# Wider OR-search of the adjacency stages on VectorE, and block 0 of each following propagation pass multiplied early on TensorE

A Trainium2 kernel in raw Bass, reviewed for correctness before it was run.

## The reference

~~~python
import numpy as np
import jax
import jax.numpy as jnp
def _softmax(x, axis=-1):
    return jax.nn.softmax(x, axis=axis)
def _gelu(x):
    return jax.nn.gelu(x, approximate=True)
def _silu(x):
    return jax.nn.silu(x)
def _sigmoid(x):
    return jax.nn.sigmoid(x)
def _layernorm(x, axis=-1, eps=1e-05):
    m = jnp.mean(x, axis=axis, keepdims=True)
    v = jnp.var(x, axis=axis, keepdims=True)
    return (x - m) / jnp.sqrt(v + eps)
def _scatter_add(tgt, idx, src, axis=0):
    return tgt.at[idx].add(src)
def _segment_sum(src, seg, n):
    return jax.ops.segment_sum(src, seg, n)
kernel_name = 'mk_gnn_resnorm_d2_gnn_r16_8ba629'
def setup_inputs(seed: int=0):
    np.random.seed(seed)
    _w = jnp.asarray
    def _rec_inputs():
        import jax
        import jax.numpy as jnp
        _gk = jax.random.key(seed)
        x = -0.000202 + 1 * jax.random.normal(jax.random.fold_in(_gk, 1), (6250, 64), jnp.float32)
        src = jax.random.randint(jax.random.fold_in(_gk, 2), (200000,), 0, 6250, jnp.int32)
        dst = jnp.minimum((6250 * jax.random.uniform(jax.random.fold_in(_gk, 3), (200000,)) ** 2.0).astype(jnp.int32), 99999)
        _o = jnp.argsort(dst, stable=True)
        src = src[_o]
        dst = dst[_o]
        edge_attr_16 = 6.40344e-05 + 1.00026 * jax.random.normal(jax.random.fold_in(_gk, 12), (200000, 16), jnp.float32)
        return (x, src, dst, edge_attr_16)
    x, src, dst, edge_attr_16 = _rec_inputs()
    def _L0_gnn_setup():
        import jax, jax.numpy as jnp
        import numpy as np
        N_NODES = 6250
        N_EDGES = 80000
        D_IN = 64
        D_HID = 128
        D_OUT = 64
        def sage_conv(x, src, dst, W_l, b_l, W_r, n_nodes):
            msg = x[src]
            agg = jax.ops.segment_sum(msg, dst, num_segments=n_nodes)
            cnt = jax.ops.segment_sum(jnp.ones((src.shape[0], 1), x.dtype), dst, num_segments=n_nodes)
            mean = agg / jnp.maximum(cnt, 1.0)
            return mean @ W_l.T + b_l + x @ W_r.T
        key = jax.random.key(seed)
        ks = jax.random.split(key, 8)
        x = jax.random.normal(ks[0], (N_NODES, D_IN), dtype=jnp.float32)
        edge_index = jax.random.randint(ks[1], (2, N_EDGES), 0, N_NODES, dtype=jnp.int64)
        s = 0.05
        W_l1 = jax.random.normal(ks[2], (D_HID, D_IN), dtype=jnp.float32) * s
        b_l1 = jnp.zeros((D_HID,), dtype=jnp.float32)
        W_r1 = jax.random.normal(ks[3], (D_HID, D_IN), dtype=jnp.float32) * s
        W_l2 = jax.random.normal(ks[4], (D_OUT, D_HID), dtype=jnp.float32) * s
        b_l2 = jnp.zeros((D_OUT,), dtype=jnp.float32)
        W_r2 = jax.random.normal(ks[5], (D_OUT, D_HID), dtype=jnp.float32) * s
        return {'x': x, 'edge_index': edge_index, 'W_l1': W_l1, 'b_l1': b_l1, 'W_r1': W_r1, 'W_l2': W_l2, 'b_l2': b_l2, 'W_r2': W_r2}
    _L0_gnn_all = _L0_gnn_setup()
    _L0_gnn_in = {k: v for k, v in _L0_gnn_all.items() if k in ('W_l1', 'b_l1', 'W_r1', 'W_l2', 'b_l2', 'W_r2')}
    del _L0_gnn_all
    def _L1_gnn_setup():
        import jax, jax.numpy as jnp
        import numpy as np
        N, E, IN, H, EC = (3125, 50000, 64, 64, 16)
        CAT = 2 * IN + EC
        def _mp_layer(x, src_f, dst_f, ea_f, W, b):
            n = x.shape[0]
            m = jnp.concatenate([x[dst_f], x[src_f], ea_f], axis=1) @ W.T + b
            agg = jax.ops.segment_sum(m, dst_f, num_segments=n)
            return jax.nn.relu(agg)
        def _batchnorm(x, gamma, beta, eps=1e-05):
            mu = x.mean(axis=0)
            var = x.var(axis=0)
            return (x - mu) * jax.lax.rsqrt(var + eps) * gamma + beta
        key = jax.random.key(seed)
        ks = jax.random.split(key, 8)
        s = 1.0 / np.sqrt(CAT)
        return {'x': jax.random.normal(ks[0], (N, IN), jnp.float32), 'edge_src': jax.random.randint(ks[1], (E,), 0, N, jnp.int32), 'edge_dst': jax.random.randint(ks[2], (E,), 0, N, jnp.int32), 'edge_attr': jax.random.normal(ks[3], (E, EC), jnp.float32), 'W0': jax.random.normal(ks[4], (H, CAT), jnp.float32) * s, 'b0': jnp.zeros((H,), jnp.float32), 'W1': jax.random.normal(ks[5], (H, CAT), jnp.float32) * s, 'b1': jnp.zeros((H,), jnp.float32), 'W2': jax.random.normal(ks[6], (H, CAT), jnp.float32) * s, 'b2': jnp.zeros((H,), jnp.float32), 'g0': jnp.ones((H,), jnp.float32), 'be0': jnp.zeros((H,), jnp.float32), 'g1': jnp.ones((H,), jnp.float32), 'be1': jnp.zeros((H,), jnp.float32)}
    _L1_gnn_all = _L1_gnn_setup()
    _L1_gnn_in = {k: v for k, v in _L1_gnn_all.items() if k in ('W0', 'b0', 'W1', 'b1', 'W2', 'b2', 'g0', 'be0', 'g1', 'be1')}
    del _L1_gnn_all
    return {'x': x, 'src': src, 'dst': dst, 'edge_attr_16': edge_attr_16, 'L0_gnn_W_l1': _L0_gnn_in['W_l1'], 'L0_gnn_b_l1': _L0_gnn_in['b_l1'], 'L0_gnn_W_r1': _L0_gnn_in['W_r1'], 'L0_gnn_W_l2': _L0_gnn_in['W_l2'], 'L0_gnn_b_l2': _L0_gnn_in['b_l2'], 'L0_gnn_W_r2': _L0_gnn_in['W_r2'], 'L1_gnn_W0': _L1_gnn_in['W0'], 'L1_gnn_b0': _L1_gnn_in['b0'], 'L1_gnn_W1': _L1_gnn_in['W1'], 'L1_gnn_b1': _L1_gnn_in['b1'], 'L1_gnn_W2': _L1_gnn_in['W2'], 'L1_gnn_b2': _L1_gnn_in['b2'], 'L1_gnn_g0': _L1_gnn_in['g0'], 'L1_gnn_be0': _L1_gnn_in['be0'], 'L1_gnn_g1': _L1_gnn_in['g1'], 'L1_gnn_be1': _L1_gnn_in['be1']}
def reference(x, src, dst, edge_attr_16, L0_gnn_W_l1, L0_gnn_b_l1, L0_gnn_W_r1, L0_gnn_W_l2, L0_gnn_b_l2, L0_gnn_W_r2, L1_gnn_W0, L1_gnn_b0, L1_gnn_W1, L1_gnn_b1, L1_gnn_W2, L1_gnn_b2, L1_gnn_g0, L1_gnn_be0, L1_gnn_g1, L1_gnn_be1):
    import jax
    import jax.numpy as jnp
    def _L0_gnn_ref(x, edge_index, W_l1, b_l1, W_r1, W_l2, b_l2, W_r2):
        import jax, jax.numpy as jnp
        import numpy as np
        N_NODES = 6250
        N_EDGES = 80000
        D_IN = 64
        D_HID = 128
        D_OUT = 64
        def sage_conv(x, src, dst, W_l, b_l, W_r, n_nodes):
            msg = x[src]
            agg = jax.ops.segment_sum(msg, dst, num_segments=n_nodes)
            cnt = jax.ops.segment_sum(jnp.ones((src.shape[0], 1), x.dtype), dst, num_segments=n_nodes)
            mean = agg / jnp.maximum(cnt, 1.0)
            return mean @ W_l.T + b_l + x @ W_r.T
        src, dst = (edge_index[0], edge_index[1])
        n = x.shape[0]
        h = sage_conv(x, src, dst, W_l1, b_l1, W_r1, n)
        h = jax.nn.relu(h)
        out = sage_conv(h, src, dst, W_l2, b_l2, W_r2, n)
        return out
    def _L1_gnn_ref(x, edge_src, edge_dst, edge_attr, W0, b0, W1, b1, W2, b2, g0, be0, g1, be1):
        import jax, jax.numpy as jnp
        import numpy as np
        N, E, IN, H, EC = (3125, 50000, 64, 64, 16)
        CAT = 2 * IN + EC
        def _mp_layer(x, src_f, dst_f, ea_f, W, b):
            n = x.shape[0]
            m = jnp.concatenate([x[dst_f], x[src_f], ea_f], axis=1) @ W.T + b
            agg = jax.ops.segment_sum(m, dst_f, num_segments=n)
            return jax.nn.relu(agg)
        def _batchnorm(x, gamma, beta, eps=1e-05):
            mu = x.mean(axis=0)
            var = x.var(axis=0)
            return (x - mu) * jax.lax.rsqrt(var + eps) * gamma + beta
        n = x.shape[0]
        loop = jnp.arange(n, dtype=edge_src.dtype)
        src_f = jnp.concatenate([edge_src, loop])
        dst_f = jnp.concatenate([edge_dst, loop])
        ea_f = jnp.concatenate([edge_attr, jnp.ones((n, edge_attr.shape[1]), edge_attr.dtype)], axis=0)
        h = _mp_layer(x, src_f, dst_f, ea_f, W0, b0)
        h = jax.nn.relu(_batchnorm(h, g0, be0))
        h = _mp_layer(h, src_f, dst_f, ea_f, W1, b1)
        h = jax.nn.relu(_batchnorm(h, g1, be1))
        h = _mp_layer(h, src_f, dst_f, ea_f, W2, b2)
        return h
    edge_index = jnp.stack([src, dst])
    x = _layernorm(x + _L0_gnn_ref(x, edge_index, L0_gnn_W_l1, L0_gnn_b_l1, L0_gnn_W_r1, L0_gnn_W_l2, L0_gnn_b_l2, L0_gnn_W_r2), axis=-1)
    x = _layernorm(x + _L1_gnn_ref(x, src, dst, edge_attr_16, L1_gnn_W0, L1_gnn_b0, L1_gnn_W1, L1_gnn_b1, L1_gnn_W2, L1_gnn_b2, L1_gnn_g0, L1_gnn_be0, L1_gnn_g1, L1_gnn_be1), axis=-1)
    return x
_drawn_inputs = setup_inputs
def setup_inputs(seed=0):
    import zlib
    import numpy as np
    out = dict(_drawn_inputs(seed))
    spreads = {'L0_gnn_b_l1': (0.0, 0.1),
     'L0_gnn_b_l2': (0.0, 0.1),
     'L1_gnn_b0': (0.0, 0.1),
     'L1_gnn_b1': (0.0, 0.1),
     'L1_gnn_b2': (0.0, 0.1),
     'L1_gnn_g0': (1.0, 0.2),
     'L1_gnn_be0': (0.0, 0.1),
     'L1_gnn_g1': (1.0, 0.2),
     'L1_gnn_be1': (0.0, 0.1)}
    factors = {}
    for name, (base, spread) in spreads.items():
        noise = np.random.default_rng([zlib.crc32(name.encode()), seed]).standard_normal(out[name].shape)
        drawn = base * np.exp(spread * noise) if base else spread * noise
        out[name] = jnp.asarray(drawn.astype(out[name].dtype))
    for name, factor in factors.items():
        out[name] = (out[name] * factor).astype(out[name].dtype)
    return out
~~~

## The kernel before

This version passed the check below.

Parts that the change does not touch are left out, as marked.

~~~python
import math
from contextlib import ExitStack
import concourse.bass as bass
from concourse import mybir
N = 6250
E = 200000
NT = 49
NP = NT * 128
D = 8
NW = 782
W1 = D * NT
SW = 256
NST = 25
LASTW = NW * D - 24 * SW
TAIL = N - 48 * 128
LO = 2048.0
CS = 1 / 8
EPS = 1e-5
Z = 4.5
SLOTS = []
for _w in range(NW):
    _n = E * (math.sqrt(min((_w + 1) * D, N) / N) - math.sqrt(_w * D / N))
    SLOTS.append(math.ceil((_n + Z * math.sqrt(_n)) / 128))
FIRST = [sum(SLOTS[:w]) for w in range(NW + 1)]
NS = FIRST[NW]
TS = -(-NS // 128)
NSP = TS * 128
BAND = {}
# ... lines 29 to 34 left out
BS = 16
QUEUE = [[], []]
PLACE = {}
# ... lines 38 to 42 left out
COL = [0, -(-NW // BS) * BS]
BATCHES = sorted((QUEUE[_q][_b], _q, _b // BS) for _q in range(2) for _b in range(0, len(QUEUE[_q]), BS))
TURN = {(_q, _b): _i for _i, (_k, _q, _b) in enumerate(BATCHES)}
WT = -(-NW // 128)
WIN = [0] * NSP
# ... lines 48 to 50 left out
XT = NW // 128
SPREAD = [(t, kt) for t in range(XT, TS) for kt in sorted({w // 128 for w in WIN[t * 128:(t + 1) * 128]})]
assert COL[1] + -(-len(QUEUE[1]) // BS) * BS <= TS * 128
EP = -(-(E + 128 * max(SLOTS)) // 128) * 128
RW = 250
NR = E // RW
GS = 64
NG = -(-NS // GS)
RB = 3
NB = 13
NA = 0
f32, f16, f8, i32, u8, u16 = mybir.dt.float32, mybir.dt.float16, mybir.dt.float8e4, mybir.dt.int32, mybir.dt.uint8, mybir.dt.uint16
ALU = mybir.AluOpType
ACT = mybir.ActivationFunctionType
AX = mybir.AxisListType
def stage_width(s):
    return SW if s < NST - 1 else LASTW
def blk(b):
    return 512 if b < NB - 1 else LASTW
def scratch(x):
    return x[:].rearrange("p a b -> p (a b)").bitcast(f32).rearrange("p (a b) -> p a b", b=64)
def gnn(nc, ins, out):
    ctx = ExitStack()
    with ctx:
        def sb(name, shape, dt=f32):
            return ctx.enter_context(nc.sbuf_tensor(name, shape, dt))
        def sem(name):
            return ctx.enter_context(nc.semaphore(name))
        m = {
            "adj": nc.dram_tensor("adj", [NST, 128, NT * SW], f8, kind="Internal").ap(),
            "ea_sum": nc.dram_tensor("ea_sum", [33, NP], f32, kind="Internal").ap(),
            "edges": nc.dram_tensor("edges", [EP], i32, kind="Internal").ap(),
            "ends": nc.dram_tensor("ends", [NR], i32, kind="Internal").ap(),
            "y_d": nc.dram_tensor("y_d", [NP, 64], f32, kind="Internal").ap(),
            "agg": nc.dram_tensor("agg", [64, NB * 512], f32, kind="Internal").ap(),
            "rc_d": nc.dram_tensor("rc_d", [NW * D], f32, kind="Internal").ap(),
            "starts": nc.dram_tensor("starts", [WT * 128], i32, kind="Internal").ap(),
# ... lines 88 to 107 left out
def build(nc, ins, m):
    ctx = ExitStack()
    with ctx:
        def sb(name, shape, dt=f32):
            return ctx.enter_context(nc.sbuf_tensor(name, shape, dt))
        def ps(name, shape, dt=f32):
            return ctx.enter_context(nc.psum_tensor(name, shape, dt))
        def sem(name):
            return ctx.enter_context(nc.semaphore(name))
# ... lines 117 to 122 left out
        PW = [ps(f"PW{i}", [128, 2, 512]) for i in range(3)]
        PA = [ps(f"PA{i}", [33, 512]) for i in range(2)]
        prepare(nc, ins, m, keyT, loT, dstT, iotak, startr, PW, PA)
        NARROW = max(b - a for a, b in (BAND[k] for k in QUEUE[1])) * NT
        oh_key = [[sb("ohk0", [128, BS // 4, W1, 4], f16)[:],
                   m["Xop"][1][:].rearrange("p a b -> p (a b)").rearrange("p (g v s) -> p g v s", v=W1, s=4)],
                  [sb(f"ohn{i}", [128, BS // 4, NARROW, 4], f16)[:] for i in range(2)]]
        oh_lo = sb("oh_lo", [128, 4, BS // 4, 128, 4], f16)
        oh_dst = sb("oh_dst", [128, 4, BS // 4, D, 4], f16)
        eaf = sb("eaf", [128, 3, GS, 16])
        ead = sb("ead", [128, 2, GS, 16])
        ea16 = sb("ea16", [128, 3, GS, 33], f16)
        stage = sb("stage", [128, 2, NT * SW], f8)
        eas = sb("eas", [33, 2, SW])
        big = sb("big", [128, NA * NST + 1])
        bits = sb("bits", [128, NT * SW // 8], u16)
        junk = sb("junk", [128, NT * SW // 4], f8)
        orr = sb("orr", [128, 2])
        fl = sb("fl", [1, 4])
        s_el = [sem(f"s_el{i}") for i in range(3)]
        s_ep = [sem(f"s_ep{i}") for i in range(3)]
        s_hi = sem("s_hi")
        s_df = sem("s_df")
        s_cv = sem("s_cv")
        s_one = sem("s_one")
        s_big = sem("s_big")
        s_bits = sem("s_bits")
        s_oh = sem("s_oh")
        s_pe = sem("s_pe")
        s_wev = sem("s_wev")
        s_eas = sem("s_eas")
        s_st = [sem(f"s_st{i}") for i in range(2)]
        s_eo = [sem(f"s_eo{i}") for i in range(2)]
        s_fv = sem("s_fv")
        s_fp = sem("s_fp")
# ... lines 158 to 192 left out
                if g >= 2:
                    g_.wait_ge(s_cv, g - 1)
                nc.gpsimd.tensor_tensor(ead[:, g % 2, 0:n, :], eaf[:, g % 3, 0:n, :], ea16[:, g % 3, 0:n, 0:16],
                                        ALU.subtract).then_inc(s_df, 1)
        @block.vector
        def _(v):
            nc.vector.memset(bits[:], 0).then_inc(s_bits, 1)
            def search(st):
                v.wait_ge(s_wev, last_pair(st))
                n = NT * stage_width(st) // 4
                for i in range(NA, 4):
                    v.wait_ge(s_bits, (4 - NA) * st + i - NA + 1)
                    nc.vector.tensor_tensor(bits[:, 0:n // 2], bits[:, 0:n // 2],
                                            stage[:, st % 2, i * n:(i + 1) * n].bitcast(u16),
                                            ALU.bitwise_or).then_inc(s_bits, 1)
            st = 0
            for i, (k, q, b) in enumerate(BATCHES):
                while FIRST[2 * last_pair(st)] + 4 * BS <= k:
                    search(st)
                    st += 1
                slots = QUEUE[q][b * BS:(b + 1) * BS]
# ... lines 214 to 218 left out
                for n, table, out in ((128, loT, oh_lo[:, r]), (D, dstT, oh_dst[:, r]),
                                      (width, keyT, oh_key[q][b % 2][:, :, 0:width, :])):
                    shape = [128, BS // 4, n, 4]
                    last = nc.vector.tensor_tensor(
                        out, iotak[:, 0:n, :].rearrange("p (o v) s -> p o v s", o=1).broadcast_to(shape),
                        table[:, c:c + BS].rearrange("p (g o s) -> p g o s", o=1, s=4).broadcast_to(shape),
                        ALU.is_equal)
                last.then_inc(s_oh, 1)
            v.wait_ge(m["s_w"], 16 * 17)
            nc.vector.tensor_scalar(m["wl1"][:], m["wl1"][:], m["scl"][:, 0:1], None, ALU.mult)
            for i in range(3):
                nc.vector.tensor_scalar(m["ws"][i][:], m["ws"][i][:], m["scl"][:, 0:1], None, ALU.mult)
                nc.vector.tensor_scalar(m["wc"][i][:], m["wc"][i][:], m["scl"][0:97, 1:2], None, ALU.mult)
            nc.vector.tensor_tensor(m["R"][:], m["R"][:],
                                    m["b2"][:].rearrange("p (o f) -> p o f", o=1).broadcast_to([128, NT, 64]),
                                    ALU.add)
            v.wait_ge(s_wev, NW // 2)
            nc.vector.tensor_reduce(orr[:, 0:1], over[:], AX.X, ALU.add).then_inc(s_fv, 1)
            for st in range(st, NST):
                search(st)
            v.wait_ge(s_bits, (4 - NA) * NST + 1)
            nc.vector.tensor_single_scalar(bits[:], bits[:], 0x4040, ALU.bitwise_and).then_inc(s_fv, 1)
            v.wait_ge(s_fv, 2)
            nc.vector.tensor_reduce(big[:, NA * NST:NA * NST + 1], bits[:], AX.X, ALU.max).then_inc(s_fv, 1)
            v.wait_ge(s_fv, 3)
            v.wait_ge(s_big, NA * NST)
            nc.vector.tensor_reduce(orr[:, 1:2], big[:], AX.X, ALU.add).then_inc(s_fv, 1)
            v.wait_ge(s_fp, 1)
            nc.vector.tensor_single_scalar(fl[:, 0:1], PW[0][0:1, 0, 0:1], E * CS, ALU.is_equal)
            nc.vector.tensor_single_scalar(fl[:, 1:2], PW[0][0:1, 1, 0:1], CS / 2, ALU.is_lt).then_inc(s_fv, 1)
            v.wait_ge(s_fv, 5)
            nc.vector.tensor_tensor(fl[:, 2:3], fl[:, 0:1], fl[:, 1:2], ALU.min).then_inc(s_fv, 1)
            v.wait_ge(s_fv, 6)
            nc.vector.tensor_single_scalar(m["flag"][:, 0:1], fl[:, 2:3], 0.5, ALU.is_lt)
        @block.tensor
        def _(pe):
            ready = 0
            for w in range(NW):
                q, st = w // 2, w // 32
                if w % 2 == 0 and q >= 3:
                    pe.wait_ge(s_wev, q - 2)
                if w % 32 == 0 and st >= 2:
                    pe.wait_ge(s_eas, st - 1)
                for k in range(FIRST[w], FIRST[w + 1]):
# ... lines 263 to 276 left out
                    nc.tensor.matmul(PA[st % 2][:, c:c + D], ea16[:, g % 3, k - g * GS, :], oh_dst[:, r, x, :, s],
                                     start=start, stop=stop).then_inc(s_pe, 1)
            pe.wait_ge(s_fv, 4)
            nc.tensor.matmul(PW[0][0:1, 0, 0:1], orr[:, 0:1], m["scl"][:, 3:4], start=True, stop=True)
            nc.tensor.matmul(PW[0][0:1, 1, 0:1], orr[:, 1:2], m["scl"][:, 3:4], start=True, stop=True).then_inc(s_fp, 1)
        @block.scalar
        def _(act):
            waiting = []
            def high(g):
# ... lines 286 to 290 left out
                    act.wait_ge(s_pe, GS * (g - 2))
                nc.scalar.copy(ea16[:, g % 3, 0:n, 0:16], eaf[:, g % 3, 0:n, :]).then_inc(s_hi, 1)
                waiting.append(g)
            def low():
                for g in waiting:
                    n = min(GS, NS - g * GS)
                    act.wait_ge(s_df, g + 1)
                    nc.scalar.mul(ea16[:, g % 3, 0:n, 16:32], ead[:, g % 2, 0:n, :], LO).then_inc(s_cv, 1)
                waiting.clear()
            def search(st, i):
                n = NT * stage_width(st) // 4
                if st or i:
                    act.wait_ge(s_big, NA * st + i)
                nc.scalar.activation(junk[:, 0:n], stage[:, st % 2, n * i:n * (i + 1)], ACT.Relu, bias=-15.0 * CS, saturate=False,
                                     accum_out=big[:, NA * st + i:NA * st + i + 1]).then_inc(s_big, 1)
            act.wait_ge(s_one, 1)
            g = 0
            for q in range(NW // 2):
                while g < NG and GS * (g - 1) < FIRST[2 * q + 2]:
                    high(g)
                    g += 1
                st, o = q // 16, q % 16 * 16
                n = stage_width(st)
                act.wait_ge(s_pe, FIRST[2 * q + 2])
                if o == 0 and st >= 2:
                    act.wait_ge(s_st[st % 2], 16 * (st // 2))
                    act.wait_ge(s_bits, (4 - NA) * (st - 1) + 1)
                view = stage[:, st % 2, 0:NT * n].rearrange("p (h d) -> p h d", h=NT)
                nc.scalar.activation(
                    view[:, :, o:o + 16].rearrange("p h (b d) -> p h b d", b=2),
                    PW[q % 3][:, :, 0:W1].rearrange("p b (d h) -> p h b d", h=NT), ACT.Copy, scale=CS,
                    accum_out=over[:, q:q + 1], saturate=False).then_inc(s_wev, 1)
                low()
                if st and q % 16 in (1, 4) and q % 16 // 4 < NA:
                    act.wait_ge(s_wev, 16 * st)
                    search(st - 1, q % 16 // 4)
                if q + 1 == last_pair(st):
                    if st >= 2:
                        act.wait_ge(s_eo[st % 2], 16 * (st // 2))
                    nc.scalar.copy(eas[:, st % 2, 0:n], PA[st % 2][:, 0:n]).then_inc(s_eas, 1)
                    act.wait_ge(s_wev, q + 1)
                    act.dma_start(m["adj"][st, :, 0:NT * n].bitcast(u8), stage[:, st % 2, 0:NT * n].bitcast(u8)).then_inc(s_st[st % 2], 16)
                    act.wait_ge(s_eas, st + 1)
                    act.dma_start(m["ea_sum"][:, st * SW:st * SW + n], eas[:, st % 2, 0:n]).then_inc(s_eo[st % 2], 16)
            act.wait_ge(s_wev, NW // 2)
            for st in (NST - 2, NST - 1):
                for i in range(NA):
                    if st == NST - 1 or i > q % 16 // 4:
                        search(st, i)
            for i in range(2):
                act.wait_ge(s_st[i], 16 * (13 - i))
                act.wait_ge(s_eo[i], 16 * (13 - i))
def prepare(nc, ins, m, keyT, loT, dstT, iotak, startr, PW, PA):
    ctx = ExitStack()
    with ctx:
        def sb(name, shape, dt=f32):
            return ctx.enter_context(nc.sbuf_tensor(name, shape, dt))
        def sem(name):
            return ctx.enter_context(nc.semaphore(name))
        C = EP // 128
        GRP = [(t0, min(4, TS - t0)) for t0 in range(0, TS, 4)]
# ... lines 352 to 361 left out
        M = sb("M", [128, len(SPREAD), 128])
        jk = sb("jk", [128, 2, NR], f16)
        L = sb("L", [128, WT])
        Li = sb("Li", [128, WT], i32)
        G = sb("G", [128, WT, RW], i32)
# ... lines 367 to 399 left out
        def _(sp):
# ... lines 401 to 417 left out
            sp.wait_ge(s_std, 16)
            sp.dma_start(startr[:], m["starts"][0:NW].rearrange("(o a) -> o a", o=1)).then_inc(s_str, 16)
            sp.wait_ge(s_str, 16)
        @block.scalar
        def _(act):
            act.dma_start(m["ident"][:], ins["c_id"]).then_inc(s_wl, 16)
            act.dma_start(m["R"][:], ins["x"].rearrange("(t p) f -> p t f", p=128)).then_inc(s_x, 16)
            act.dma_start(iotak[:], ins["c_iotak"].rearrange("p (a b) -> p a b", b=4)).then_inc(s_wl, 16)
            for key in ("sel", "istk", "scl", "wl1", "wr1", "w2", "b1", "gb"):
# ... lines 427 to 457 left out
        def _(v):
# ... lines 459 to 465 left out
            for i, (t, kt) in enumerate(SPREAD):
                last = nc.vector.tensor_scalar(M[:, i, :], win[:, t * 128:(t + 1) * 128], cp[:, 0:1], 128.0 * kt,
                                               ALU.subtract, ALU.is_equal)
            last.then_inc(s_M, 1)
            v.wait_ge(s_er, 16)
            for t in range(WT):
# ... lines 472 to 477 left out
            nc.vector.tensor_tensor(pk[:], pk[:], sn[:], ALU.bitwise_or).then_inc(s_pk, 1)
            v.wait_ge(s_x, 16)
            X, rest = m["Xop"][0], scratch(m["Xop"][1])
            own(nc.vector.tensor_copy(X[:, :, 0:64], m["R"][:]))
# ... lines 482 to 543 left out
def layers(nc, ins, m, out):
    ctx = ExitStack()
    with ctx:
        def sb(name, shape, dt=f32):
            return ctx.enter_context(nc.sbuf_tensor(name, shape, dt))
        def ps(name, shape, dt=f32):
            return ctx.enter_context(nc.psum_tensor(name, shape, dt))
        def sem(name):
            return ctx.enter_context(nc.semaphore(name))
# ... lines 553 to 592 left out
def general(nc, ins, m, t, p, sem):
# ... lines 594 to 615 left out
    with nc.Block() as block:
        @block.sync
        def _(sp):
# ... lines 619 to 622 left out
            with sp.If(v == 1):
# ... lines 624 to 627 left out
                for half in halves:
# ... lines 629 to 635 left out
                    for b in half:
                        sp.wait_ge(s_e, b + 1)
                        if p < 0:
                            sp.dma_start(m["ea_sum"][0:16, b * 512:b * 512 + blk(b)],
                                         goh[0:16, 0:blk(b)]).then_inc(s_ed, 16)
                            sp.dma_start(m["ea_sum"][32:33, b * 512:b * 512 + blk(b)],
                                         goh[16:17, 0:blk(b)]).then_inc(s_ed, 16)
                            sp.dma_start(m["ea_sum"][16:32, b * 512:b * 512 + blk(b)],
                                         t["rc"][0:16, 1, 0:blk(b)]).then_inc(s_ed, 16)
                            sp.wait_ge(s_ed, 48 * (b + 1))
                        else:
                            sp.dma_start(m["agg"][:, b * 512:b * 512 + blk(b)], goh[0:64, 0:blk(b)]).then_inc(s_ed, 16)
                            sp.wait_ge(s_ed, 16 * (b + 1))
        @block.gpsimd
# ... lines 650 to 670 left out
        def _(v):
            f = v.value_load(m["flag"][0:1, 0:1], min_val=0, max_val=1)
            with v.If(f == 1):
                if p >= 1:
                    X = m["Xop"][p % 2]
                    nc.vector.scalar_tensor_tensor(scratch(m["Xop"][(p + 1) % 2]), X[:, :, 64:128], 1 / LO,
                                                   X[:, :, 0:64], ALU.mult, ALU.add).then_inc(s_y, 1)
                nc.vector.memset(goh, 0.0)
                nc.vector.memset(t["rc"][:, 1, :], 0.0)
                nc.vector.memset(msg[:], 0.0).then_inc(s_k, 1)
                v.wait_ge(s_y0, 16)
                for h, half in enumerate(halves):
# ... lines 683 to 699 left out
                    for i, b in enumerate(half):
                        n = blk(b)
                        if b:
                            v.wait_ge(s_ed, (48 if p < 0 else 16) * b)
                        if p in (0, 1):
                            v.wait_ge(s_rc, b + 1)
                            w = t["rc"][0:64, 0, 0:n]
                            nc.vector.tensor_single_scalar(w, t["PB"][:, 0:n], 1.0, ALU.max).then_inc(s_k, 1)
                            v.wait_ge(s_k, 2 + 3 * b)
                            nc.vector.reciprocal(w, w).then_inc(s_k, 1)
                            v.wait_ge(s_k, 3 + 3 * b)
                            nc.vector.tensor_tensor(goh[0:64, 0:n], flat[i][:, 0:n], w, ALU.mult).then_inc(s_k, 1)
                            v.wait_ge(s_k, 4 + 3 * b)
                            v.sem_inc(s_e, 1)
                        elif p >= 2:
                            nc.vector.tensor_tensor(goh[0:64, 0:n], flat[i][:, 0:n],
                                                    m["F"][0:64, b * 512:b * 512 + n], ALU.add).then_inc(s_e, 1)
                        else:
                            nc.vector.tensor_copy(goh[0:rows, 0:n], flat[i][:, 0:n]).then_inc(s_e, 1)
                    if h == 0:
                        v.wait_ge(s_ed, (48 if p < 0 else 16) * 7)
                        nc.vector.memset(goh, 0.0).then_inc(s_zz, 1)
        @block.tensor
        def _(pe):
            v = pe.value_load(m["flag"][0:1, 0:1], min_val=0, max_val=1)
            with pe.If(v == 1):
                pe.wait_ge(s_k, 1)
                for h, half in enumerate(halves):
                    if h:
                        pe.wait_ge(s_zz, 2)
                    for i, b in enumerate(half):
                        last = nc.tensor.matmul(flat[i], msg[:, 0:rows], goh, start=True, stop=False)
                    last.then_inc(s_k2, 1)
                    with pe.Fori(0, nch):
                        for i, b in enumerate(half):
                            pe.wait_ge(s_oh, 1).then_inc(s_oh, -1)
                            nc.tensor.matmul(flat[i], msg[:, 0:rows], goh, start=False,
                                             stop=False).then_inc(s_go, 1)
                    pe.wait_ge(s_zz, 2 * h + 1)
                    for i, b in enumerate(half):
                        last = nc.tensor.matmul(flat[i], msg[:, 0:rows], goh, start=False, stop=True)
                    last.then_inc(s_z, 1)
                    if p in (0, 1):
                        for b in half:
# ... lines 744 to 748 left out
def setup(nc, ins, m, t, sem, past):
# ... lines 750 to 755 left out
    with nc.Block() as block:
# ... lines 757 to 762 left out
        def _(sp):
            sp.dma_start(t["cnt"][:], m["ea_sum"][32, 0:NW * D].rearrange("(p c) -> p c", p=16)).then_inc(s_cl, 16)
            sp.dma_start(m["F"][64:97, 0:NW * D], m["ea_sum"][:, 0:NW * D]).then_inc(s_ea, 16)
            sp.wait_ge(s_cr, 3)
            sp.dma_start(m["rc_d"].rearrange("(p c) -> p c", p=16), t["cnt"][:]).then_inc(t["s_cd"], 16)
            sp.wait_ge(s_ea, 16)
        @block.vector
        def _(v):
            v.wait_ge(s_cl, 16)
            nc.vector.tensor_single_scalar(t["cnt"][:], t["cnt"][:], 1.0, ALU.max).then_inc(s_cr, 1)
            v.wait_ge(s_cr, 1)
            nc.vector.reciprocal(t["cnt"][:], t["cnt"][:]).then_inc(s_cr, 1)
            v.wait_ge(s_cr, 2)
            nc.vector.tensor_single_scalar(t["cnt"][:], t["cnt"][:], 1 / CS, ALU.mult).then_inc(s_cr, 1)
        @block.tensor
        def _(pe):
            for i in range(3):
                last = nc.tensor.matmul(t["PB"][:, i:i + 1], m["wc"][i][64:97, :], m["scl"][64:97, 2:3], start=True,
                                        stop=True)
            last.then_inc(s_bp, 1)
        @block.scalar
        def _(act):
            act.wait_ge(s_bp, 1)
            nc.scalar.copy(t["bag"][:, 4:7], t["PB"][:, 0:3])
def propagate(nc, m, t, p, sem, out, past):
    F, R, Xop, Xnew = m["F"], m["R"], m["Xop"][p % 2], m["Xop"][(p + 1) % 2]
    S, rc, hT, dd, sq, stt = (t[k] for k in ("S", "rc", "hT", "dd", "sq", "st"))
    PM, PC, PH, PG = t["PM"], t["PC"], t["PH"], t["PG"]
    conv = p - 2
    s_c = [sem("c0"), sem("c1")]
    s_r = sem("r")
    s_S = sem("S")
    s_ok = sem("ok")
    s_t1 = sem("t1")
    s_t2 = sem("t2")
    s_h = sem("h")
    s_hr = sem("hr")
    s_g = sem("g")
    s_gd = sem("gd")
    s_v = sem("v")
    s_a = sem("a")
    s_a2 = sem("a2")
    s_b = sem("b")
    s_t = sem("t")
    s_te = sem("te")
    s_o = [sem("o0"), sem("o1")]
    mm0 = NB * p
    nk = [0]
    def tiles(b):
        return (4, 128) if b < NB - 1 else (1, LASTW)
    def ring(b):
        i = (NB - RB) * p + b - RB
        return i % 2, i // 2 + 1
    with nc.Block() as block:
        @block.sync
        def _(sp):
# ... lines 819 to 828 left out
            if p == 0:
                for b in range(1, RB):
                    for h in range(2):
                        sp.dma_start(t["Ares"][:, b, h, :], m["adj"][2 * b + h]).then_inc(t["s_res"][b], 16)
            for b in range(RB):
                factors(b + 2)
# ... lines 835 to 838 left out
            for b in range(RB, NB):
# ... lines 840 to 844 left out
                i = ring(b)[0]
                sp.wait_ge(t["s_mm"], mm0 + b + 1)
                for h in range(2 if nxt < NB - 1 else 1):
                    n = stage_width(2 * nxt + h)
                    sp.dma_start(t["Aring"][:, i, h, 0:NT * n], m["adj"][2 * nxt + h, :, 0:NT * n]).then_inc(
                        t["s_ar"][i][h], 16)
        @block.gpsimd
        def _(g):
# ... lines 853 to 856 left out
            def hand_over(b):
                n = blk(b)
                g.wait_ge(s_S, b + 1)
                with g.If(flag == 1):
                    nc.gpsimd.memset(S[64:128, b % 2, 0:n], 0.0).then_inc(s_t1, 1)
# ... lines 862 to 881 left out
        def _(pe):
            def main(b):
# ... lines 884 to 888 left out
                    i, k = ring(b)
                    a = t["Aring"][:, i]
                    pe.wait_ge(t["s_ar"][i][0], 16 * k)
                    if b < NB - 1:
                        last_slot = ((NB - RB) * p + NB - 1 - RB) % 2
                        lag = sum(1 for z in range(p) if ((NB - RB) * z + NB - 1 - RB) % 2 == i)
                        pe.wait_ge(t["s_ar"][i][1], 16 * (k - lag))
                if b >= 2:
                    pe.wait_ge(s_S, b - 1)
                for h in range(NT):
                    if b < NB - 1:
                        rhs = a.rearrange("p s (h d) -> p s h d", h=NT)[:, :, h, :]
                        o = PM[b % 2][:, 0:n].rearrange("p (s d) -> p s d", s=2)
                    else:
                        rhs = a[:, 0, 0:NT * n].rearrange("p (h d) -> p h d", h=NT)[:, h, :]
                        o = PM[b % 2][:, 0:n]
                    last = nc.tensor.matmul(o, Xop[:, h, :], rhs, start=h == 0, stop=h == NT - 1)
                last.then_inc(t["s_mm"], 1)
            def post(b):
                n, c = blk(b), b * 512
                pe.wait_ge(s_ok, b + 1)
                if p >= 2:
                    pe.wait_ge(s_r, b + 1)
                if p == 0:
                    if b >= 2:
                        pe.wait_ge(s_hr, b - 1)
                    nc.tensor.matmul(PH[b % 2][:, 0:n], m["wl1"][:], S[:, b % 2, 0:n], start=True, stop=False)
                    nc.tensor.matmul(PH[b % 2][:, 0:n], m["wr1"][:], F[0:64, c:c + n], start=False,
                                     stop=True).then_inc(s_h, 1)
                elif p == 1:
# ... lines 919 to 921 left out
                    for j in range(q):
                        last = nc.tensor.matmul(PG[b % 2][0:P, j, 0:64], S[:, b % 2, j * 128:j * 128 + P],
                                                m["istk"][:], start=True, stop=True)
                    last.then_inc(s_g, 1)
                else:
                    if b >= 2:
                        pe.wait_ge(s_hr, b - 1)
                    o = PH[b % 2][0:64, 0:n]
                    nc.tensor.matmul(o, m["ws"][conv][:], S[:, b % 2, 0:n], start=True, stop=False)
                    nc.tensor.matmul(o, m["wc"][conv][:], F[:, c:c + n], start=False, stop=True).then_inc(s_h, 1)
            def post2(b):
                n, P = tiles(b)
                if p == 0:
# ... lines 935 to 937 left out
                    for j in range(n):
                        last = nc.tensor.matmul(PG[b % 2][0:P, j, :], hT[:, b % 2, j * 128:j * 128 + P],
                                                m["w2"][:], start=True, stop=True)
                    last.then_inc(s_g, 1)
                elif p == 1:
                    pe.wait_ge(s_gd, b + 1)
                    if b >= 1:
                        pe.wait_ge(s_te, b)
                    for j in range(n):
                        last = nc.tensor.transpose(t["PB"][:, j * 128:j * 128 + P], R[0:P, 4 * b + j, :],
                                                   m["ident"][0:P, 0:P])
                    last.then_inc(s_t, 1)
                elif p == 4:
                    pe.wait_ge(s_hr, b + 1)
                    if b >= 2:
                        pe.wait_ge(s_v, b - 1)
                    for j in range(n):
                        last = nc.tensor.transpose(PG[b % 2][0:P, j, 0:64],
                                                   F[0:64, b * 512 + j * 128:b * 512 + j * 128 + P],
                                                   m["ident"][0:64, 0:64])
                    last.then_inc(s_g, 1)
            for i in range(NB + 2):
                if i < NB:
                    main(i)
                if 1 <= i <= NB:
                    post(i - 1)
                if i >= 2:
                    post2(i - 2)
        @block.vector
        def _(v):
            k = [0]
            s_own = sem("own")
            def own(instr):
                k[0] += 1
                instr.then_inc(s_own, 1)
                v.wait_ge(s_own, k[0])
            def norm(b, P, n, final):
                x = R[0:P, 4 * b:4 * b + n, :]
# ... lines 976 to 983 left out
                own(nc.vector.tensor_tensor(q, d, d, ALU.mult))
                nc.vector.tensor_reduce(s[:, 2, 0:n], q, AX.X, ALU.add).then_inc(s_a, 1)
                v.wait_ge(s_a2, b + 1)
                own(nc.vector.reciprocal(s[:, 1, 0:n], s[:, 3, 0:n]))
                return nc.vector.tensor_tensor(d if final else x, d, wide(s[:, 1, 0:n]), ALU.mult)
            def sums(b):
                n, c = blk(b), b * 512
                v.wait_ge(t["s_mm"], mm0 + b + 1)
                if b >= 2:
                    v.wait_ge(s_g if p == 1 else s_h, b - 1)
                v.wait_ge(s_c[b % 2], 16 * (b // 2 + 1))
                if p <= 1:
                    nc.vector.tensor_tensor(S[:, b % 2, 0:n], PM[b % 2][:, 0:n], rc[:, b % 2, 0:n],
                                            ALU.mult).then_inc(s_S, 1)
                    v.wait_ge(s_S, b + 1)
                    v.sem_inc(s_r, 1)
                else:
                    nc.vector.tensor_single_scalar(S[64:128, b % 2, 0:n], PM[b % 2][64:128, 0:n], 1 / CS, ALU.mult)
                    nc.vector.scalar_tensor_tensor(S[0:64, b % 2, 0:n], PM[b % 2][0:64, 0:n], 1 / CS,
                                                   F[0:64, c:c + n], ALU.mult, ALU.add).then_inc(s_S, 1)
                    v.wait_ge(s_S, b + 1)
                    nc.vector.scalar_tensor_tensor(F[0:64, c:c + n], rc[0:64, b % 2, 0:n], 1.0, F[0:64, c:c + n],
                                                   ALU.add, ALU.mult).then_inc(s_r, 1)
            def rest(b):
                n, P = tiles(b)
                c = slice(4 * b, 4 * b + n)
                pg = PG[b % 2][0:P, 0:n]
                def split(x):
                    own(nc.vector.tensor_copy(Xnew[0:P, c, 0:64], x))
                    low = sq[0:P, b % 2, 0:n, :]
                    own(nc.vector.tensor_tensor(low, x, Xnew[0:P, c, 0:64], ALU.subtract))
                    nc.vector.tensor_single_scalar(Xnew[0:P, c, 64:128], low, LO, ALU.mult)
                if p == 0:
                    v.wait_ge(s_g, b + 1)
                    nc.vector.tensor_tensor(R[0:P, c, :], pg[:, :, 64:128], R[0:P, c, :], ALU.add)
                    split(pg[:, :, 0:64])
                    v.sem_inc(s_gd, 1)
                elif p == 1:
                    v.wait_ge(s_g, b + 1)
                    nc.vector.tensor_tensor(R[0:P, c, :], pg[:, :, 0:64], R[0:P, c, :], ALU.add).then_inc(s_v, 1)
                    v.wait_ge(s_v, b + 1)
                    norm(b, P, n, False).then_inc(s_gd, 1)
                    v.wait_ge(s_gd, b + 1)
                    split(R[0:P, c, :])
# ... lines 1028 to 1031 left out
                else:
                    v.wait_ge(s_g, b + 1)
                    nc.vector.tensor_tensor(R[0:P, c, :], pg[:, :, 0:64], R[0:P, c, :], ALU.add).then_inc(s_v, 1)
                    v.wait_ge(s_v, b + 1)
                    norm(b, P, n, True).then_inc(s_gd, 1)
# ... lines 1037 to 1042 left out
            if p in (2, 3):
                bag, l = t["bag"], p - 2
                v.wait_ge(s_v, NB)
                own(nc.vector.bn_aggr(bag[:, 0:2], t["bst"][:]))
                nc.vector.tensor_single_scalar(bag[:, 2:3], bag[:, 1:2], EPS, ALU.add).then_inc(s_a, 1)
                v.wait_ge(s_a2, 1)
                own(nc.vector.reciprocal(bag[:, 2:3], bag[:, 3:4]))
# ... lines 1050 to 1056 left out
        def copy_back(act, b):
            act.wait_ge(s_t, b + 1)
            nc.scalar.copy(F[0:64, b * 512:b * 512 + blk(b)], t["PB"][:, 0:blk(b)]).then_inc(s_te, 1)
        @block.scalar
        def _(act):
            for b in range(NB):
                n, P = tiles(b)
                w, c = blk(b), b * 512
                if p == 0:
# ... lines 1066 to 1068 left out
                    nc.scalar.activation(hT[:, b % 2, 0:w], PH[b % 2][:, 0:w], ACT.Relu,
                                         bias=m["b1"][:, 0:1]).then_inc(s_hr, 1)
                elif p == 1:
                    act.wait_ge(s_a, b + 1)
# ... lines 1073 to 1076 left out
                else:
                    act.wait_ge(s_h, b + 1)
                    nc.scalar.activation(F[0:64, c:c + w], PH[b % 2][0:64, 0:w], ACT.Relu,
                                         bias=t["bag"][:, 4 + conv:5 + conv]).then_inc(s_hr, 1)
                    if p == 4 and b >= 2:
                        act.wait_ge(s_a, b - 1)
# ... lines 1083 to 1092 left out
def normalise(nc, m, t, p, sem):
# ... lines 1094 to 1098 left out
    s_l = sem("nl")
    def tiles(b):
        return (4, 128) if b < NB - 1 else (1, LASTW)
    with nc.Block() as block:
        @block.scalar
        def _(act):
            for b in range(NB + 2):
                if b < NB:
                    n, c = blk(b), b * 512
                    nc.scalar.activation(F[0:64, c:c + n], F[0:64, c:c + n], ACT.Relu, bias=bag[:, 3:4],
                                         scale=bag[:, 2:3]).then_inc(s_a, 1)
                if b >= 2:
                    n, P = tiles(b - 2)
                    act.wait_ge(s_v, b - 1)
                    nc.scalar.mul(Xop[0:P, 4 * (b - 2):4 * (b - 2) + n, 64:128], low[0:P, b % 2, 0:n, :],
                                  LO).then_inc(s_l, 1)
        @block.tensor
        def _(pe):
            for b in range(NB):
                n, P = tiles(b)
                pe.wait_ge(s_a, b + 1)
                if b >= 2:
                    pe.wait_ge(s_v, b - 1)
                for j in range(n):
                    last = nc.tensor.transpose(t["PG"][b % 2][0:P, j, 0:64],
                                               F[0:64, b * 512 + j * 128:b * 512 + j * 128 + P],
                                               m["ident"][0:64, 0:64])
                last.then_inc(s_t, 1)
        @block.vector
        def _(v):
            for b in range(NB):
# ... lines 1130 to 1132 left out
                v.wait_ge(s_t, b + 1)
                nc.vector.tensor_copy(Xop[0:P, c, 0:64], x).then_inc(s_y, 1)
                v.wait_ge(s_y, b + 1)
                if b >= 2:
                    v.wait_ge(s_l, b - 1)
                nc.vector.tensor_tensor(low[0:P, b % 2, 0:n, :], x, Xop[0:P, c, 0:64], ALU.subtract).then_inc(s_v, 1)
def kernel(**inputs):
    import numpy as np
# ... lines 1141 to 1168 left out
    arr["c_iotak"] = np.tile(np.repeat(np.arange(W1, dtype=np.float16), 4), (128, 1))
    arr["c_iotaf"] = np.tile(np.arange(512, dtype=np.float32), (128, 1))
# ... lines 1171 to 1187 left out
    for name, v in arr.items():
        v = np.ascontiguousarray(v)
        arrays["in_" + name] = v
        ins[name] = nc.dram_tensor("in_" + name, v.shape, mybir.dt.from_np(v.dtype), kind="ExternalInput").ap()
    out = nc.dram_tensor("out", [N, 64], f32, kind="ExternalOutput").ap()
# ... lines 1193 to 1196 left out
~~~

## The change

The overflow search of the staged fp8 adjacency drops its unused ScalarE share and folds each stage in two wide bitwise ORs on VectorE instead of four narrow ones. The adjacency matmuls move into a helper, `multiply`. TensorE then uses idle time at the end of passes 0 and 1, and during `normalise` after passes 2 and 3, to compute block 0 of the next pass tile by tile as each group of `Xop` tiles is finished. Later passes therefore skip `main(0)` and find its product already in `PM[0]`.

~~~diff
--- before.py
+++ after.py
@@ -57,9 +57,8 @@
 GS = 64
 NG = -(-NS // GS)
 RB = 3
 NB = 13
-NA = 0
 f32, f16, f8, i32, u8, u16 = mybir.dt.float32, mybir.dt.float16, mybir.dt.float8e4, mybir.dt.int32, mybir.dt.uint8, mybir.dt.uint16
 ALU = mybir.AluOpType
 ACT = mybir.ActivationFunctionType
 AX = mybir.AxisListType
@@ -133,20 +132,18 @@
         ead = sb("ead", [128, 2, GS, 16])
         ea16 = sb("ea16", [128, 3, GS, 33], f16)
         stage = sb("stage", [128, 2, NT * SW], f8)
         eas = sb("eas", [33, 2, SW])
-        big = sb("big", [128, NA * NST + 1])
-        bits = sb("bits", [128, NT * SW // 8], u16)
-        junk = sb("junk", [128, NT * SW // 4], f8)
+        big = sb("big", [128, 1])
+        bits = sb("bits", [128, NT * SW // 4], u16)
         orr = sb("orr", [128, 2])
         fl = sb("fl", [1, 4])
         s_el = [sem(f"s_el{i}") for i in range(3)]
         s_ep = [sem(f"s_ep{i}") for i in range(3)]
         s_hi = sem("s_hi")
         s_df = sem("s_df")
         s_cv = sem("s_cv")
         s_one = sem("s_one")
-        s_big = sem("s_big")
         s_bits = sem("s_bits")
         s_oh = sem("s_oh")
         s_pe = sem("s_pe")
         s_wev = sem("s_wev")
@@ -198,11 +195,11 @@
         def _(v):
             nc.vector.memset(bits[:], 0).then_inc(s_bits, 1)
             def search(st):
                 v.wait_ge(s_wev, last_pair(st))
-                n = NT * stage_width(st) // 4
-                for i in range(NA, 4):
-                    v.wait_ge(s_bits, (4 - NA) * st + i - NA + 1)
+                n = NT * stage_width(st) // 2
+                for i in range(2):
+                    v.wait_ge(s_bits, 2 * st + i + 1)
                     nc.vector.tensor_tensor(bits[:, 0:n // 2], bits[:, 0:n // 2],
                                             stage[:, st % 2, i * n:(i + 1) * n].bitcast(u16),
                                             ALU.bitwise_or).then_inc(s_bits, 1)
             st = 0
@@ -235,15 +232,14 @@
             v.wait_ge(s_wev, NW // 2)
             nc.vector.tensor_reduce(orr[:, 0:1], over[:], AX.X, ALU.add).then_inc(s_fv, 1)
             for st in range(st, NST):
                 search(st)
-            v.wait_ge(s_bits, (4 - NA) * NST + 1)
+            v.wait_ge(s_bits, 2 * NST + 1)
             nc.vector.tensor_single_scalar(bits[:], bits[:], 0x4040, ALU.bitwise_and).then_inc(s_fv, 1)
             v.wait_ge(s_fv, 2)
-            nc.vector.tensor_reduce(big[:, NA * NST:NA * NST + 1], bits[:], AX.X, ALU.max).then_inc(s_fv, 1)
+            nc.vector.tensor_reduce(big[:], bits[:], AX.X, ALU.max).then_inc(s_fv, 1)
             v.wait_ge(s_fv, 3)
-            v.wait_ge(s_big, NA * NST)
-            nc.vector.tensor_reduce(orr[:, 1:2], big[:], AX.X, ALU.add).then_inc(s_fv, 1)
+            nc.vector.tensor_copy(orr[:, 1:2], big[:]).then_inc(s_fv, 1)
             v.wait_ge(s_fp, 1)
             nc.vector.tensor_single_scalar(fl[:, 0:1], PW[0][0:1, 0, 0:1], E * CS, ALU.is_equal)
             nc.vector.tensor_single_scalar(fl[:, 1:2], PW[0][0:1, 1, 0:1], CS / 2, ALU.is_lt).then_inc(s_fv, 1)
             v.wait_ge(s_fv, 5)
@@ -296,14 +292,8 @@
                     n = min(GS, NS - g * GS)
                     act.wait_ge(s_df, g + 1)
                     nc.scalar.mul(ea16[:, g % 3, 0:n, 16:32], ead[:, g % 2, 0:n, :], LO).then_inc(s_cv, 1)
                 waiting.clear()
-            def search(st, i):
-                n = NT * stage_width(st) // 4
-                if st or i:
-                    act.wait_ge(s_big, NA * st + i)
-                nc.scalar.activation(junk[:, 0:n], stage[:, st % 2, n * i:n * (i + 1)], ACT.Relu, bias=-15.0 * CS, saturate=False,
-                                     accum_out=big[:, NA * st + i:NA * st + i + 1]).then_inc(s_big, 1)
             act.wait_ge(s_one, 1)
             g = 0
             for q in range(NW // 2):
                 while g < NG and GS * (g - 1) < FIRST[2 * q + 2]:
@@ -313,31 +303,23 @@
                 n = stage_width(st)
                 act.wait_ge(s_pe, FIRST[2 * q + 2])
                 if o == 0 and st >= 2:
                     act.wait_ge(s_st[st % 2], 16 * (st // 2))
-                    act.wait_ge(s_bits, (4 - NA) * (st - 1) + 1)
+                    act.wait_ge(s_bits, 2 * (st - 1) + 1)
                 view = stage[:, st % 2, 0:NT * n].rearrange("p (h d) -> p h d", h=NT)
                 nc.scalar.activation(
                     view[:, :, o:o + 16].rearrange("p h (b d) -> p h b d", b=2),
                     PW[q % 3][:, :, 0:W1].rearrange("p b (d h) -> p h b d", h=NT), ACT.Copy, scale=CS,
                     accum_out=over[:, q:q + 1], saturate=False).then_inc(s_wev, 1)
                 low()
-                if st and q % 16 in (1, 4) and q % 16 // 4 < NA:
-                    act.wait_ge(s_wev, 16 * st)
-                    search(st - 1, q % 16 // 4)
                 if q + 1 == last_pair(st):
                     if st >= 2:
                         act.wait_ge(s_eo[st % 2], 16 * (st // 2))
                     nc.scalar.copy(eas[:, st % 2, 0:n], PA[st % 2][:, 0:n]).then_inc(s_eas, 1)
                     act.wait_ge(s_wev, q + 1)
                     act.dma_start(m["adj"][st, :, 0:NT * n].bitcast(u8), stage[:, st % 2, 0:NT * n].bitcast(u8)).then_inc(s_st[st % 2], 16)
                     act.wait_ge(s_eas, st + 1)
                     act.dma_start(m["ea_sum"][:, st * SW:st * SW + n], eas[:, st % 2, 0:n]).then_inc(s_eo[st % 2], 16)
-            act.wait_ge(s_wev, NW // 2)
-            for st in (NST - 2, NST - 1):
-                for i in range(NA):
-                    if st == NST - 1 or i > q % 16 // 4:
-                        search(st, i)
             for i in range(2):
                 act.wait_ge(s_st[i], 16 * (13 - i))
                 act.wait_ge(s_eo[i], 16 * (13 - i))
 def prepare(nc, ins, m, keyT, loT, dstT, iotak, startr, PW, PA):
@@ -783,8 +765,20 @@
         @block.scalar
         def _(act):
             act.wait_ge(s_bp, 1)
             nc.scalar.copy(t["bag"][:, 4:7], t["PB"][:, 0:3])
+def multiply(nc, t, a, x, b, tiles):
+    n = blk(b)
+    for h in tiles:
+        if b < NB - 1:
+            rhs = a.rearrange("p s (h d) -> p s h d", h=NT)[:, :, h, :]
+            o = t["PM"][b % 2][:, 0:n].rearrange("p (s d) -> p s d", s=2)
+        else:
+            rhs = a[:, 0, 0:NT * n].rearrange("p (h d) -> p h d", h=NT)[:, h, :]
+            o = t["PM"][b % 2][:, 0:n]
+        last = nc.tensor.matmul(o, x[:, h, :], rhs, start=h == 0, stop=h == NT - 1)
+    if h == NT - 1:
+        last.then_inc(t["s_mm"], 1)
 def propagate(nc, m, t, p, sem, out, past):
     F, R, Xop, Xnew = m["F"], m["R"], m["Xop"][p % 2], m["Xop"][(p + 1) % 2]
     S, rc, hT, dd, sq, stt = (t[k] for k in ("S", "rc", "hT", "dd", "sq", "st"))
     PM, PC, PH, PG = t["PM"], t["PC"], t["PH"], t["PG"]
@@ -799,8 +793,9 @@
     s_hr = sem("hr")
     s_g = sem("g")
     s_gd = sem("gd")
     s_v = sem("v")
+    s_x = sem("x")
     s_a = sem("a")
     s_a2 = sem("a2")
     s_b = sem("b")
     s_t = sem("t")
@@ -894,17 +889,9 @@
                         lag = sum(1 for z in range(p) if ((NB - RB) * z + NB - 1 - RB) % 2 == i)
                         pe.wait_ge(t["s_ar"][i][1], 16 * (k - lag))
                 if b >= 2:
                     pe.wait_ge(s_S, b - 1)
-                for h in range(NT):
-                    if b < NB - 1:
-                        rhs = a.rearrange("p s (h d) -> p s h d", h=NT)[:, :, h, :]
-                        o = PM[b % 2][:, 0:n].rearrange("p (s d) -> p s d", s=2)
-                    else:
-                        rhs = a[:, 0, 0:NT * n].rearrange("p (h d) -> p h d", h=NT)[:, h, :]
-                        o = PM[b % 2][:, 0:n]
-                    last = nc.tensor.matmul(o, Xop[:, h, :], rhs, start=h == 0, stop=h == NT - 1)
-                last.then_inc(t["s_mm"], 1)
+                multiply(nc, t, a, Xop, b, range(NT))
             def post(b):
                 n, c = blk(b), b * 512
                 pe.wait_ge(s_ok, b + 1)
                 if p >= 2:
@@ -955,15 +942,27 @@
                         last = nc.tensor.transpose(PG[b % 2][0:P, j, 0:64],
                                                    F[0:64, b * 512 + j * 128:b * 512 + j * 128 + P],
                                                    m["ident"][0:64, 0:64])
                     last.then_inc(s_g, 1)
+            def ahead(first, end):
+                for h in range(first, end):
+                    if h == first or h % 4 == 0:
+                        pe.wait_ge(s_x, h // 4 + 1)
+                    multiply(nc, t, t["Ares"][:, 0], Xnew, 0, [h])
             for i in range(NB + 2):
-                if i < NB:
+                if i < NB and (i > 0 or p == 0):
                     main(i)
                 if 1 <= i <= NB:
                     post(i - 1)
+                if p in (0, 1) and i == NB:
+                    pe.wait_ge(s_S, NB)
+                    ahead(0, 20)
+                if p in (0, 1) and i == NB + 1:
+                    ahead(20, 36)
                 if i >= 2:
                     post2(i - 2)
+            if p in (0, 1):
+                ahead(36, NT)
         @block.vector
         def _(v):
             k = [0]
             s_own = sem("own")
@@ -1011,9 +1010,9 @@
                 def split(x):
                     own(nc.vector.tensor_copy(Xnew[0:P, c, 0:64], x))
                     low = sq[0:P, b % 2, 0:n, :]
                     own(nc.vector.tensor_tensor(low, x, Xnew[0:P, c, 0:64], ALU.subtract))
-                    nc.vector.tensor_single_scalar(Xnew[0:P, c, 64:128], low, LO, ALU.mult)
+                    nc.vector.tensor_single_scalar(Xnew[0:P, c, 64:128], low, LO, ALU.mult).then_inc(s_x, 1)
                 if p == 0:
                     v.wait_ge(s_g, b + 1)
                     nc.vector.tensor_tensor(R[0:P, c, :], pg[:, :, 64:128], R[0:P, c, :], ALU.add)
                     split(pg[:, :, 0:64])
@@ -1113,9 +1112,14 @@
                     nc.scalar.mul(Xop[0:P, 4 * (b - 2):4 * (b - 2) + n, 64:128], low[0:P, b % 2, 0:n, :],
                                   LO).then_inc(s_l, 1)
         @block.tensor
         def _(pe):
-            for b in range(NB):
+            for b in range(NB + 2):
+                if b >= 2:
+                    pe.wait_ge(s_l, b - 1)
+                    multiply(nc, t, t["Ares"][:, 0], Xop, 0, range(4 * (b - 2), min(NT, 4 * (b - 1))))
+                if b >= NB:
+                    continue
                 n, P = tiles(b)
                 pe.wait_ge(s_a, b + 1)
                 if b >= 2:
                     pe.wait_ge(s_v, b - 1)
~~~

## The check

The check is the build for the chip, then a run in the instruction-level simulator with its race detector on. The run must end, and the outputs must be finite and agree with the reference within bounds. The ways it can end:

A. it passes
B. a data race: two accesses to the same memory (SBUF, PSUM or DRAM) that nothing orders, a PSUM bank conflict among them
C. a semaphore race: a wait that different increments can meet, or an increment or clear that is not ordered with a wait and can change what the wait sees
D. deadlock or hang: instructions wait on each other for ever, whether the build finds the cycle, the simulator stops, or the run times out
E. NaN or inf turns up in an output or on the way
F. wrong values: finite, but they differ from the reference by more than the check allows
G. a read of memory that was never written or still holds another tile's data, or an access out of bounds
H. the build refuses the kernel: no space, an operand or instruction that the hardware rules do not allow, or a check of the builder such as low-precision accumulation
I. the chip stops the program with an error

## The review, before the run

**PM[0] reuse (most at risk).** Block 12 also uses `PM[0]` (12 % 2 = 0), so the early product must not start before `sums(12)` has read it.
- In passes 0 and 1, `pe.wait_ge(s_S, NB)` needs 13. The thirteenth `s_S` increment sits on the only instruction that reads `PM[0]` for block 12.
- In `normalise`, the previous readers belong to the preceding Block. The old code already relied on that boundary for `F` and `bag`.
- Between the early product and the next `sums(0)`, `general` uses PSUM only under the flag. If the flag were set, the `PM` result would be replaced anyway.

**Operand readiness in passes 0 and 1.** `split` writes the high half and waits through `own`. It then writes the scaled low half with `.then_inc(s_x, 1)`.
- There is one increment per block, 13 in all.
- `ahead` waits for `h // 4 + 1` at 0, 4, … 48, so its last wait is 13. Tile h belongs to block h // 4, and block 12 has the single tile 48.
- Pass p+1 reads `Xop[(p+1)%2]`, which is `Xnew`.
- Rows 112–127 of tile 48 were also read by the former `main(0)`; their contents do not change.

**Operand readiness in normalise.** `pe.wait_ge(s_l, b - 1)` covers block b-2. ScalarE increments `s_l` after `s_v`, and VectorE raises `s_v` after waiting on `s_y`, so both halves are complete. The ranges run 0–3 through 48–48 with no gap.

**Deadlock, passes 0 and 1.**
- At i = 13, TensorE has finished `post(12)` and `post2(10)`. `ahead(0, 20)` needs only `rest(4)`.
- `ahead(20, 36)` needs `rest(8)`, and `post2(11)` has been issued by then.
- `ahead(36, NT)` needs `rest(12)` and comes after `post2(12)`, which feeds it in pass 0.
- In pass 1, `rest` depends on `post` and on ScalarE's `s_a2`. A `copy_back` ahead of the square root for `rest(8)` needs at most `post2(8)`, issued at i = 10.

**Deadlock, normalise.** At b = 14, TensorE wants `s_l` = 13. ScalarE needs `s_v` = 13, which needs transpose 12, issued at b = 12. This closes.

**s_mm accounting.** `multiply` increments only at h = 48, once per block. Pass 0 ends at 14, pass 1 at 27, pass 2 with `normalise` at 40, pass 3 at 53 and pass 4 at 65. `sums(0)` of pass p waits for 13p + 1, which has been reached. The ring refills wait for blocks 3 and up, so the early increment releases none of them too soon.

**PSUM accumulation.** The group in `PM[0]` stays open across matmuls and transposes into `PG` and `PB`. The Trainium skill's page "PSUM — Partial Sum Buffer" limits the clearing of written-bits to the bank and quadrants being written, so those starts leave this sum alone. Start is at h = 0 and stop at h = 48, in the original order, so the numerics do not change.

**Ares[:, 0].** It is resident, and TensorE consumed it in pass 0's `main(0)`. The visible later loads go to indices 1 and 2 in pass 0 and to `Aring`.

**Search.**
- A full stage is 12,544 bytes. Each half is 6,272 bytes, or 3,136 u16, exactly the width of `bits`. The last stage (width 112) gives halves of 2,744 bytes, or 1,372 u16.
- `s_bits` is 1 + 2 per stage, ending at 51. ScalarE's `2 * (st - 1) + 1` means searches 0 to st-2 are done, which is what reuse of that stage slot needs.
- `bits` grows by 3,136 bytes per partition and `junk` frees the same amount.
- With one column, the copy of `big` equals the former sum. The `s_fv` steps stay 1 to 6.
- The removed final ScalarE `s_wev` wait repeats the wait before the last stage's store.

**Least trust.** The interleaving of `ahead` with `post2` deserves the least trust, because it relies on partly hidden loop orders on ScalarE and VectorE. The visible dependencies leave several blocks of slack.

Chances: A 91%, B 3%, C 1%, D 2%, E 0.5%, F 1%, G 0.5%, H 0.5%, I 0.5%.

Forecast: A.

## The result

The version passed the check.

## Why

The run passed. No run of a variant is shown, so every slip below is not run.

**PM[0] handed on in passes 0 and 1.** Block 12 and the next pass's block 0 share `PM[0]`. TensorE writes it early only after `pe.wait_ge(s_S, NB)`. The thirteenth `s_S` increment is attached to the `S` multiply that reads `PM[0]` for block 12. If nothing else ordered the two, a lower target would have let the matmul overwrite that read.

**Operands.** `split` writes the high half, waits on it through `own`, and then raises `s_x` on the write of the scaled low half. One block is one increment, and `ahead` waits for `h // 4 + 1`, ending at 13 for tile 48. Raising `s_x` on the first copy instead would have exposed an unfinished low half. In `normalise`, `pe.wait_ge(s_l, b - 1)` covers block b-2. ScalarE raises `s_l` after `s_v`, and VectorE raises `s_v` after waiting on `s_y`.

**Order of TensorE's queue in pass 0.** In code order, i = 13 holds `post(12)`, `ahead(0, 20)` and `post2(11)`. Then i = 14 holds `ahead(20, 36)` and `post2(12)`, and `ahead(36, NT)` follows the loop.
- Tiles 0–19 need `rest(0)` to `rest(4)`. Tiles 20–35 need up to `rest(8)`.
- Only the last range needs `rest(12)`, whose `s_g` comes from `post2(12)`, already issued.
- A first range reaching tile 47 would need `rest(11)`. That waits for `s_g` from `post2(11)`, which would stand behind the waiting TensorE: a deadlock.

**s_mm.** `multiply` increments only when the range ends at tile 48. The guard `i < NB and (i > 0 or p == 0)` removes the later `main(0)`. With early products after passes 0 to 3, totals are 14, 27, 40, 53 and finally 65. `sums(0)` wants 13p + 1, which is 14, 27, 40 and 53 for passes 1 to 4. Without the guard, pass 1 would reach 15 after repeating block 0, and `sums(1)`, which waits for 15, could read `PM[1]` before block 1 was multiplied.

**Accumulation.** The helper keeps `start=h == 0, stop=h == NT - 1` on the absolute tile number. On a chip, a start on the first tile of each call would have discarded the earlier partial sum and left finite wrong values.

**Search.** A half stage is 49 · 256 / 2 = 6,272 bytes, or 3,136 u16, the new width of `bits`. Each OR waits for `2 * st + i + 1`, so the chain is ordered. The initial memset plus 50 ORs gives 51, the final `2 * NST + 1`. ScalarE's `2 * (st - 1) + 1` means searches 0 to st-2 are done before that stage slot is written again. Leaving `bits` at its old width would have put the OR outside the tensor.

**Not settled.** The bank allocation of `PM`, part of the VectorE and ScalarE loop order, and the call order in `layers` are in lines left out. The normalise product's `PM[0]` reuse leans on the Block boundary before it. Nothing shown says whether the flagged `general` path ran with an early product in `PM[0]`.

## On a chip

No chip run and no timing is shown, so whether the early product shortens the kernel is open. The Trainium skill's page "PSUM — Partial Sum Buffer" says the chip does not guard the written-bit rules and that a violation shows only as wrong numbers. By the code, the `PM[0]` sum relies on nothing else starting a group in its bank between tile 0 and tile 48.

## The review in hindsight

The forecast was right. Three steps decided it: the thirteenth `s_S` increment tied to the last reader of `PM[0]`, the `s_x` and `s_l` waits traced to both halves of `Xop`, and the `s_mm` total carried through all five passes. Placing each `ahead` range against the `post2` calls already issued settled the order of TensorE's queue in pass 0 with block numbers.

Two steps were firmer than the printed code allows. "If the flag were set, the `PM` result would be replaced anyway" rests on how `general`'s result is merged, most of which is left out. The pass 1 claim that `copy_back` "needs at most `post2(8)`" depends on ScalarE lines that are also left out. The review did say that the interleaving relies on partly hidden loop orders and named it as the place of least trust, so its doubt was placed well.

## What to carry to other kernels

When work of the next phase is moved into the tail of the current one, find the last reader of the accumulator it will overwrite and the last writer of each operand half, and check that a wait, directly or through other waits, or a Block boundary orders the new work after each of them. On TensorE, whose matmuls run in program order, place every new wait against the instructions that still stand behind it, because one of them may feed the awaited increment. For a semaphore that counts across phases, recompute its running total in every phase, including the removal of the work that was moved. Keep start and stop flags tied to the absolute position in the sum when a loop is cut into ranges.
